# A change to a kernel

A Trainium2 kernel in raw Bass. Each change is traced through the code before it is run; then its result is given, and at the end why.

## The inputs

From the reference program:

~~~python
kernel_name = 'mk_adj_resnorm_d1_adj_r2_04b736'
_drawn_inputs = setup_inputs
def setup_inputs(seed: int=0):
    np.random.seed(seed)
    _w = jnp.asarray
    def _rec_inputs():
        import jax
        import jax.numpy as jnp
        _gk = jax.random.key(seed)
        x = 7.22e-05 + 1 * jax.random.normal(jax.random.fold_in(_gk, 1), (16, 512, 256), jnp.float32)
        _w = (1.0 + jnp.arange(512, dtype=jnp.float32)) ** (-0.5)
        _w = _w / _w.mean()
        _pij = jnp.clip(0.00390625 * _w[:, None] * _w[None, :], 0.0, 1.0)
        _a = jax.random.uniform(jax.random.fold_in(_gk, 2), (512, 512)) < _pij
        _a = jnp.logical_or(_a, jnp.swapaxes(_a, -1, -2))
        _a = jnp.logical_or(_a, jnp.eye(512, dtype=bool))
        _af = _a.astype(jnp.float32)
        _af = _af * jax.random.uniform(jax.random.fold_in(_gk, 3), (512, 512), jnp.float32, 0.05, 0.00390622)
        adj = _af
        return (x, adj)
    x, adj = _rec_inputs()
    def _L0_gnn_setup():
        import jax, jax.numpy as jnp
        import numpy as np
        B, N, D, T = (64, 128, 256, 3)
        def _lin(v, W, b):
            return jnp.einsum('...i,oi->...o', v, W) + b
        key = jax.random.key(seed)
        ks = jax.random.split(key, 12)
        s2 = 1.0 / np.sqrt(2 * D)
        s1 = 1.0 / np.sqrt(D)
        return {'x': jax.random.normal(ks[0], (B, N, D), jnp.float32), 'in_mat': jax.random.uniform(ks[1], (N, N), jnp.float32) / N, 'out_mat': jax.random.uniform(ks[2], (N, N), jnp.float32) / N, 'w3_w': jax.random.normal(ks[3], (D, 2 * D), jnp.float32) * s2, 'w3_b': jnp.zeros((D,), jnp.float32), 'u3_w': jax.random.normal(ks[4], (D, D), jnp.float32) * s1, 'u3_b': jnp.zeros((D,), jnp.float32), 'w4_w': jax.random.normal(ks[5], (D, 2 * D), jnp.float32) * s2, 'w4_b': jnp.zeros((D,), jnp.float32), 'w5_w': jax.random.normal(ks[6], (D, 2 * D), jnp.float32) * s2, 'w5_b': jnp.zeros((D,), jnp.float32), 'u5_w': jax.random.normal(ks[7], (D, D), jnp.float32) * s1, 'u5_b': jnp.zeros((D,), jnp.float32)}
    _L0_gnn_all = _L0_gnn_setup()
    _L0_gnn_in = {k: v for k, v in _L0_gnn_all.items() if k in ('w3_w', 'w3_b', 'u3_w', 'u3_b', 'w4_w', 'w4_b', 'w5_w', 'w5_b', 'u5_w', 'u5_b')}
    del _L0_gnn_all
    return {'x': x, 'adj': adj, 'L0_gnn_w3_w': _L0_gnn_in['w3_w'], 'L0_gnn_w3_b': _L0_gnn_in['w3_b'], 'L0_gnn_u3_w': _L0_gnn_in['u3_w'], 'L0_gnn_u3_b': _L0_gnn_in['u3_b'], 'L0_gnn_w4_w': _L0_gnn_in['w4_w'], 'L0_gnn_w4_b': _L0_gnn_in['w4_b'], 'L0_gnn_w5_w': _L0_gnn_in['w5_w'], 'L0_gnn_w5_b': _L0_gnn_in['w5_b'], 'L0_gnn_u5_w': _L0_gnn_in['u5_w'], 'L0_gnn_u5_b': _L0_gnn_in['u5_b']}
def setup_inputs(seed=0):
    import zlib
    import numpy as np
    out = dict(_drawn_inputs(seed))
    spreads = {'L0_gnn_w3_b': (0.0, 0.462),
     'L0_gnn_u3_b': (0.0, 0.409),
     'L0_gnn_w4_b': (0.0, 0.8),
     'L0_gnn_w5_b': (0.0, 0.1),
     'L0_gnn_u5_b': (0.0, 0.1)}
    factors = {'L0_gnn_w3_w': 3.969, 'L0_gnn_w4_w': 8.0}
    for name, (base, spread) in spreads.items():
        noise = np.random.default_rng([zlib.crc32(name.encode()), seed]).standard_normal(out[name].shape)
        drawn = base * np.exp(spread * noise) if base else spread * noise
        out[name] = jnp.asarray(drawn.astype(out[name].dtype))
    for name, factor in factors.items():
        out[name] = (out[name] * factor).astype(out[name].dtype)
    return out
~~~

## The kernel

This version passes the check below. Parts that the changes do not touch are left out, as marked.

~~~python
from contextlib import ExitStack
import concourse.bass as bass
from concourse import mybir
def gated_graph_steps_kernel(nc: bass.Bass, x, adj, w3_w, w3_b, u3_w, u3_b, w4_w, w4_b,
                             w5_w, w5_b, u5_w, u5_b, out):
    F32 = mybir.dt.float32
    F32R = mybir.dt.float32r
    ALU = mybir.AluOpType
    ACT = mybir.ActivationFunctionType
    P = 128
    B, N, D = x.shape
    STEPS = 3
    SLOTS = 2
    PAIRS = B // SLOTS
    UNITS = STEPS * SLOTS
    NT = N // P
    DT = D // P
    HALVES = 2
    EPS = 1e-5
    WARM_UPS = 9
    LAST_STEP = UNITS - SLOTS
    NORMALISED_IN = (1, 2)
    QUAD = 32
    QUADS = P // QUAD
    MOVES = QUADS
    assert NT == QUADS and DT == HALVES and N == 512 and PAIRS >= 3
    def half(p, k, j):
        return 2 * UNITS * p + (2 * k + j + 1)
    def part(p, s, j):
        return 2 * SLOTS * p + (2 * s + j + 1)
    def once(p, s):
        return SLOTS * p + (s + 1)
    def summed(p, s, t):
        return SLOTS * NT * p + (NT * s + t + 1)
    def stored(p):
        return 16 * (p + 1)
    def moved(p, k):
        return 16 * MOVES * STEPS * p + 16 * MOVES * (k // SLOTS + 1)
    def x_moved(p):
        return 16 * MOVES * (p + 1)
    ctx = ExitStack()
    with ctx:
        def sb(name, shape, dt=F32):
            return ctx.enter_context(nc.sbuf_tensor(name, shape, dt))
        def sem(name):
            return ctx.enter_context(nc.semaphore(name))
        WEIGHTS = ("u3", "w4", "w3", "w5", "u5")
        BIASES = ("w3", "w4", "w5", "u3", "u5")
        ROW = 2048
        RESERVED = 16512
        def pair_of(name, shape, dt):
            return [sb(f"{name}{s}", shape, dt) for s in range(SLOTS)]
        sb("to_row", [P, (-RESERVED % ROW) // 4])
        adjT_hi = sb("adjT_hi", [P, NT, N], F32R)
        adjT_lo = sb("adjT_lo", [P, NT, N], F32R)
        wT_hi = {w: sb(f"{w}T_hi", [P, DT, D], F32R) for w in WEIGHTS}
        wT_lo = {w: sb(f"{w}T_lo", [P, DT, D], F32R) for w in WEIGHTS}
        nat_hi = pair_of("nat_hi", [P, NT * D], F32R)
        nat_lo = pair_of("nat_lo", [P, NT * D], F32R)
        hT_hi = pair_of("hT_hi", [P, DT, N], F32R)
        hT_lo = pair_of("hT_lo", [P, DT, N], F32R)
# ... lines 62 to 65 left out
        ident = sb("ident", [P, P])
# ... lines 67 to 75 left out
        x_in = pair_of("x_in", [P, NT, D], F32)
# ... lines 77 to 81 left out
        hT = pair_of("hT", [P, DT, N], F32)
# ... lines 83 to 98 left out
        w_nat = {**w_sum, "u3": w_in["u3"], "u5": w_in["u5"]}
        banks = [ctx.enter_context(nc.psum_tensor(f"bank{i}", [P, N], F32)) for i in range(8)]
        row_bank, a_bank, gate_bank, v_bank = banks[0:2], banks[2:4], banks[4:6], banks[6:8]
        CHUNKS = 2
        WIDE = N // CHUNKS
        CHUNK_TILES = NT // CHUNKS
        chunk_bank = [v_bank, a_bank]
        tile_bank = row_bank + gate_bank
        PREP = [("adj", 0, 4), ("adj", 1, 5), ("adj", 2, 6), ("adj", 3, 7),
                ("u3", 0, 4), ("w4", 0, 5), ("u5", 0, 2), ("w3", 0, 6), ("w5", 0, 7)]
        SPLIT = {what: q + 1 for q, (what, i, bank) in enumerate(PREP)}
        x_loaded = [sem(f"x_loaded{s}") for s in range(SLOTS)]
        x_mixed_loaded = [sem(f"x_mixed_loaded{s}") for s in range(SLOTS)]
        x_kept = [sem(f"x_kept{s}") for s in range(SLOTS)]
        hT_moved = [sem(f"hT_moved{s}") for s in range(SLOTS)]
        nat_moved = [sem(f"nat_moved{s}") for s in range(SLOTS)]
        xT_moved = [sem(f"xT_moved{s}") for s in range(SLOTS)]
        y_stored = [sem(f"y_stored{s}") for s in range(SLOTS)]
        adj_loaded = [sem(f"adj_loaded{j}") for j in range(HALVES)]
        w_loaded = {w: sem(f"{w}_loaded") for w in WEIGHTS}
        bias_loaded = sem("bias_loaded")
        prep_done = sem("prep_done")
        x_transposed = sem("x_transposed")
        r_done = sem("r_done")
        z_done = sem("z_done")
        v_done = sem("v_done")
        last_v_done = sem("last_v_done")
        a_done = sem("a_done")
# ... lines 127 to 136 left out
        h_hi_ready = sem("h_hi_ready")
        nat_hi_ready = sem("nat_hi_ready")
# ... lines 139 to 141 left out
        first_hT_ready = sem("first_hT_ready")
# ... lines 143 to 151 left out
        h_lo_ready = sem("h_lo_ready")
        nat_lo_ready = sem("nat_lo_ready")
        a_lo_ready = sem("a_lo_ready")
# ... lines 155 to 168 left out
        scratch_ready = sem("scratch_ready")
# ... lines 170 to 174 left out
        x_rows = x.rearrange("b (t p) d -> b p t d", p=P)
        x_mixed_rows = x.rearrange("b (p t) d -> b p t d", p=P)
        out_rows = out.rearrange("b (t p) d -> b p t d", p=P)
        HALF = NT * D // HALVES
        def flat_half(t, j):
            return t[:, j * HALF:(j + 1) * HALF]
        def by_quads(t, j):
            return t[:, :].rearrange("p (c a i) -> p a c i", a=QUADS, i=QUAD)[:, 2 * j:2 * j + 2]
        def nat_half(t, j):
            return t[:, :].rearrange("p (a c i) -> p a c i", a=QUADS, i=QUAD)[:, 2 * j:2 * j + 2]
        def residual_rows(s, t):
            h_rows = nat[s][:, :].rearrange("p (a t d i) -> p t d a i", a=QUADS, t=NT, d=DT)
            x_row, y_row = (n[s][:, t, :].rearrange("p (d a i) -> p d a i", d=DT, a=QUADS)
                            for n in (x_res, y))
            return y_row, h_rows[:, t], x_row
        def last_row(s, t):
            h_row = nat[s][:, :].rearrange("p (a t x) -> p t a x", a=QUADS, t=NT)[:, t]
            parts = nat[s][:, :].rearrange("p (a t d i) -> p t d a i", a=QUADS, t=NT, d=DT)[:, t]
            return h_row, parts, y[s][:, t, :].rearrange("p (d a i) -> p d a i", d=DT, a=QUADS)
        def last_tile(t):
            return tile_bank[t][:, 0:D]
        def flat(t):
            return t[:, :, :].rearrange("p t d -> p (t d)")
        block = ctx.enter_context(nc.Block())
        @block.sync
        def _(sp):
            def move_h(p, k, quads=range(QUADS)):
                s = k % SLOTS
                sp.wait_ge(h_blocks_ready, half(p, k, 1))
                for a in quads:
                    sp.dma_start(nat[s][:, a * D:(a + 1) * D],
                                 h_blocks[s][a * QUAD:(a + 1) * QUAD, :].rearrange("j (b x) -> j b x", b=QUADS)
                                 ).then_inc(nat_moved[s], 16)
            def move_x(p, s):
                sp.wait_ge(x_blocks_ready, part(p, s, 1))
                for q in range(QUADS):
                    sp.dma_start(hT[s][:, :, q * P:(q + 1) * P],
                                 x_blocks[s][q * QUAD:(q + 1) * QUAD, :].rearrange("i (a d n) -> i a d n",
                                                                                  a=QUADS, d=DT)
                                 ).then_inc(hT_moved[s], 16)
            adj_rows = adj.rearrange("(t p) m -> p t m", p=P)
            columns = N // HALVES
            sp.dma_start(adj_in[:, :, 0:columns], adj_rows[:, :, 0:columns]).then_inc(adj_loaded[0], 16)
            sp.dma_start(x_in[0][:, :, :], x_rows[0]).then_inc(x_loaded[0], 16)
            sp.dma_start(adj_in[:, :, columns:N], adj_rows[:, :, columns:N]).then_inc(adj_loaded[1], 16)
            for w, src in (("u3", u3_w), ("w4", w4_w), ("w3", w3_w), ("w5", w5_w), ("u5", u5_w)):
                sp.dma_start(w_in[w][:, :, :], src.rearrange("(t p) i -> p t i", p=P)).then_inc(w_loaded[w], 16)
            sp.dma_start(x_in[1][:, :, :], x_rows[1]).then_inc(x_loaded[1], 16)
            sp.dma_start(x_mixed[1][:, :, :], x_mixed_rows[1]).then_inc(x_mixed_loaded[1], 16)
            move_x(0, 1)
            def move_last_x(p, s):
                sp.wait_ge(x_blocks_ready, part(p, 1, 1))
                for q in range(QUADS):
                    sp.dma_start(xT[s][:, :, q * P:(q + 1) * P],
                                 x_blocks[s][q * QUAD:(q + 1) * QUAD, :].rearrange("i (a d n) -> i a d n",
                                                                                  a=QUADS, d=DT)
                                 ).then_inc(xT_moved[s], 16)
            def store(p, s):
                sp.wait_ge(y_ready, once(p, s))
                sp.dma_start(out_rows[SLOTS * p + s], y[s][:, :, :]).then_inc(y_stored[s], 16)
            def pair(p, first, last):
                for k in range(UNITS - 1 if last else UNITS):
                    move_h(p, k, range(QUADS // 2) if last and k == LAST_STEP else range(QUADS))
                    if k < SLOTS and last:
                        move_last_x(p, k)
                    if k == 0 and not last:
                        if not first:
                            sp.wait_ge(y_summed, summed(p - 1, 1, NT - 1))
                        for s in range(SLOTS):
                            sp.wait_ge(x_loaded[s], 16 * p + 16)
                            sp.dma_start(x_res[s][:, :, :], x_in[s][:, :, :]).then_inc(x_kept[s], 16)
                    if k >= LAST_STEP and not last:
                        move_x(p + 1, k % SLOTS)
                    if k < LAST_STEP and not last:
                        if k == 0:
                            sp.wait_ge(nat_lo_ready, half(p, 1, 1))
                            sp.wait_ge(x_blocks_ready, part(p, 1, 1))
                            for s in range(SLOTS):
                                sp.wait_ge(x_kept[s], 16 * p + 16)
                        s = k % SLOTS
                        row = SLOTS * p + (SLOTS + s)
                        if k < SLOTS:
                            sp.dma_start(x_mixed[s][:, :, :], x_mixed_rows[row]).then_inc(x_mixed_loaded[s], 16)
                        else:
                            sp.dma_start(x_in[s][:, :, :], x_rows[row]).then_inc(x_loaded[s], 16)
                    if k in NORMALISED_IN and not first:
                        store(p - 1, NORMALISED_IN.index(k))
# ... lines 262 to 264 left out
            pair(PAIRS - 1, False, True)
            sp.wait_ge(last_y0_ready, NT)
            sp.dma_start(out_rows[B - 2], y[0][:, :, :]).then_inc(y_stored[0], 16)
            for c in range(CHUNKS):
                t = c * CHUNK_TILES
                sp.wait_ge(last_y_ready, c + 1)
                sp.dma_start(out_rows[B - 1][:, t, :], y[1][:, t, :]).then_inc(y_stored[1], 16)
            sp.wait_ge(y_stored[0], stored(PAIRS))
            sp.wait_ge(y_stored[1], stored(PAIRS) + 16 * (NT - 1))
        @block.gpsimd
        def _(pool):
            nc.gpsimd.memset(table_scratch[:, :], 0.0).then_inc(scratch_ready, 1)
            pool.sem_inc(x_mixed_loaded[0], 16)
            pool.sem_inc(x_blocks_ready, HALVES)
# ... lines 279 to 291 left out
            def inverse_deviation(p, s):
                pool.wait_ge(var_ready, once(p, s))
                nc.gpsimd.tensor_tensor(rstd[s][:, :], var_eps[s][:, :], minus_half[:, :],
                                        ALU.pow).then_inc(rstd_ready, 1)
# ... lines 296 to 305 left out
        def _(pe):
            def product(out, w_hi, w_lo, m_hi, m_lo, first, last, onto=False):
                nc.tensor.matmul(out, w_hi, m_hi, start=first, stop=False, skip_group_check=onto)
                nc.tensor.matmul(out, w_hi, m_lo, start=False, stop=False, skip_group_check=onto)
                return nc.tensor.matmul(out, w_lo, m_hi, start=False, stop=last, skip_group_check=onto)
            def weigh(bank, w, j, m_hi, m_lo, first=True, last=True, onto=False):
                for d in range(DT):
                    cols = slice(j * P, (j + 1) * P)
                    done = product(bank[:, :], wT_hi[w][:, d, cols], wT_lo[w][:, d, cols], m_hi[:, d, :], m_lo[:, d, :],
                                   first and d == 0, last and d == DT - 1, onto)
                return done
            def weigh_chunk(c, w, j, m_hi, m_lo, first, last):
                columns = slice(c * WIDE, (c + 1) * WIDE)
                out = chunk_bank[c][j][:, 0:WIDE]
                for d in range(DT):
                    cols = slice(j * P, (j + 1) * P)
                    done = product(out, wT_hi[w][:, d, cols], wT_lo[w][:, d, cols], m_hi[:, d, columns],
                                   m_lo[:, d, columns], first and d == 0, last and d == DT - 1)
                return done
            def last_candidate(p):
                k = UNITS - 1
                pe.wait_ge(v_ready, half(p, k - 1, 1))
                for c in range(CHUNKS):
                    for j in range(HALVES):
                        weigh_chunk(c, "w5", j, aT_hi, aT_lo, True, False)
                    if c == 0:
                        pe.wait_ge(rh_lo_ready, half(p, k, 1))
                    for j in range(HALVES):
                        weigh_chunk(c, "u5", j, rh_hi, rh_lo, False, True).then_inc(last_v_done, 1)
            def last_rows(p):
                pe.wait_ge(z_ready, half(p, UNITS - 1, 1))
                for c in range(CHUNKS):
                    for j in range(HALVES):
                        pe.wait_ge(last_h_ready, HALVES * c + j + 1)
                        for t in range(c * CHUNK_TILES, (c + 1) * CHUNK_TILES):
                            done = nc.tensor.transpose(last_tile(t)[:, j * P:(j + 1) * P],
                                                       hT[1][:, j, t * P:(t + 1) * P], ident[:, :])
                            if j == 1:
                                done.then_inc(last_transposed, 1)
            def first_rows(n, t, j):
                return n[0][:, t * D + j * P:t * D + (j + 1) * P]
            def first_high(t):
                pe.wait_ge(prep_hi, t + 1)
                pe.wait_ge(nat_hi_ready, half(0, 0, t // (NT // HALVES)))
                for j in range(HALVES):
                    nc.tensor.matmul(a_bank[j][:, :], first_rows(nat_hi, t, j), adjT_hi[:, t, :],
                                     start=t == 0, stop=False)
            def first_low(t, j):
                pe.wait_ge(prep_lo, t + 1)
                nc.tensor.matmul(a_bank[j][:, :], first_rows(nat_hi, t, j), adjT_lo[:, t, :],
                                 start=False, stop=False)
                pe.wait_ge(nat_lo_ready, half(0, 0, t // (NT // HALVES)))
                return nc.tensor.matmul(a_bank[j][:, :], first_rows(nat_lo, t, j), adjT_hi[:, t, :],
                                        start=False, stop=t == NT - 1)
            def adjacency(p, k, j):
                s = k % SLOTS
                for t in range(NT):
                    if j == 0 and t == 0:
                        pe.wait_ge(nat_lo_ready, half(p, k, 1))
                    hi, lo = (n[s][:, t * D + j * P:t * D + (j + 1) * P] for n in (nat_hi, nat_lo))
                    done = product(a_bank[j][:, :], hi, lo, adjT_hi[:, t, :], adjT_lo[:, t, :], t == 0, t == NT - 1)
                done.then_inc(a_done, 1)
            def prepare(q):
                what, i, bank = PREP[q]
                if what == "adj":
                    tiles = [adj_in[:, t, i * P:(i + 1) * P] for t in range(NT)]
                else:
                    tiles = [w_nat[what][:, t, d * P:(d + 1) * P] for d in range(DT) for t in range(DT)]
                for n, tile in enumerate(tiles):
                    done = nc.tensor.transpose(banks[bank][:, n * P:(n + 1) * P], tile, ident[:, :])
                done.then_inc(prep_done, 1)
            pe.wait_ge(warm_ready, 1)
            for _ in range(WARM_UPS):
                nc.tensor.matmul(v_bank[0][:, 0:P], warm[:, :], warm[:, :])
            pe.wait_ge(ident_ready, 1)
            pe.wait_ge(adj_loaded[0], 16)
            for q in range(NT // HALVES):
                prepare(q)
            pe.wait_ge(x_loaded[0], 16)
            for j in range(HALVES):
                for t in range(NT):
                    done = nc.tensor.transpose(row_bank[j][:, t * P:(t + 1) * P],
                                               x_in[0][:, t, j * P:(j + 1) * P], ident[:, :])
                done.then_inc(x_transposed, 1)
            for t in range(NT // HALVES):
                first_high(t)
            for j in range(HALVES):
                first_low(0, j)
            pe.wait_ge(adj_loaded[1], 16)
            for q in range(NT // HALVES, NT):
                prepare(q)
            for j in range(HALVES):
                first_low(1, j)
            for t in range(NT // HALVES, NT):
                first_high(t)
            for j in range(HALVES):
                for t in range(NT // HALVES, NT):
                    done = first_low(t, j)
                done.then_inc(a_done, 1)
            for q in range(NT, len(PREP)):
                w = PREP[q][0]
                if w in w_sum:
                    pe.wait_ge(w_added, 1 + list(w_sum).index(w))
                else:
                    pe.wait_ge(w_loaded[w], 16)
                if w == "u5":
                    pe.wait_ge(a_lo_ready, half(0, 0, 0))
                prepare(q)
            pe.wait_ge(prep_lo, SPLIT["u3"])
            def pair(p, last):
                for k in range(UNITS):
                    s = k % SLOTS
                    pe.wait_ge(h_lo_ready, half(p, k, 1))
                    if k > 0:
                        pe.wait_ge(z_ready, half(p, k - 1, 1))
                    for j in range(HALVES):
                        if k == 0 and j == 1:
                            pe.wait_ge(prep_lo, SPLIT["w4"])
                        weigh(gate_bank[j], "u3", j, hT_hi[s], hT_lo[s], last=False)
                    pe.wait_ge(a_lo_ready, half(p, k, 1))
                    for j in range(HALVES):
                        weigh(gate_bank[j], "w4", j, aT_hi, aT_lo, first=False).then_inc(r_done, 1)
                    if k == 0:
                        pe.wait_ge(prep_lo, len(PREP))
                    for j in range(HALVES):
                        pe.wait_ge(r_ready, half(p, k, j))
                        weigh(gate_bank[j], "w3", j, aT_hi, aT_lo, first=False, onto=True).then_inc(z_done, 1)
                    if last and k == UNITS - 1:
                        last_candidate(p)
                        continue
                    if k > 0:
                        pe.wait_ge(v_ready, half(p, k - 1, 1))
                    for j in range(HALVES):
                        weigh(v_bank[j], "w5", j, aT_hi, aT_lo, last=False)
                    pe.wait_ge(rh_lo_ready, half(p, k, 1))
                    for j in range(HALVES):
                        weigh(v_bank[j], "u5", j, rh_hi, rh_lo, first=False).then_inc(v_done, 1)
                    for j in range(HALVES):
                        adjacency(p, k + 1, j)
                if last:
                    last_rows(p)
                else:
                    pe.wait_ge(z_ready, half(p, UNITS - 1, 1))
                    pe.wait_ge(v_ready, half(p, UNITS - 1, 1))
            with pe.Fori(0, PAIRS - 1) as p:
                pair(p, False)
            pair(PAIRS - 1, True)
        @block.scalar
        def _(act):
            def state_hi(p, k, s, j):
                nc.scalar.copy(hT_hi[s][:, j, :], hT[s][:, j, :]).then_inc(h_hi_ready, 1)
            def x_state_hi(p, s):
                act.wait_ge(hT_moved[s], x_moved(p))
                for j in range(HALVES):
                    state_hi(p, s, s, j)
            def new_rows(p, s, halves=range(HALVES)):
                act.wait_ge(x_loaded[s], 16 * p + 16)
                for j in halves:
                    nc.scalar.copy(flat_half(nat_hi[s], j), flat_half(flat(x_in[s]), j)).then_inc(nat_hi_ready, 1)
            def a_high(p, k, j):
                act.wait_ge(a_done, half(p, k, j))
                nc.scalar.copy(aT_hi[:, j, :], a_bank[j][:, :]).then_inc(a_hi_ready, 1)
            def load_table():
                nc.scalar.activation(table_scratch[:, :], table_scratch[:, :], ACT.Sigmoid)
            act.wait_ge(scratch_ready, 1)
            load_table()
            for q, (what, i, bank) in enumerate(PREP):
                if q == 1:
                    new_rows(0, 0, [0])
                if q == NT // HALVES:
                    new_rows(0, 0, [1])
                    for j in range(HALVES):
                        act.wait_ge(x_transposed, j + 1)
                        nc.scalar.copy(hT_hi[0][:, j, :], row_bank[j][:, :]).then_inc(h_hi_ready, 1)
                if what == "u3":
                    for j in range(HALVES):
                        nc.scalar.copy(hT[0][:, j, :], row_bank[j][:, :]).then_inc(first_hT_ready, 1)
                    a_high(0, 0, 0)
                    a_high(0, 0, 1)
                act.wait_ge(prep_done, q + 1)
                dst = adjT_hi[:, i, :] if what == "adj" else flat(wT_hi[what])
                nc.scalar.copy(dst, banks[bank][:, :]).then_inc(prep_hi, 1)
            act.wait_ge(prep_lo, len(PREP))
            def pair(p, last):
                def candidate(k):
                    for j in range(HALVES):
                        act.wait_ge(v_done, half(p, k, j))
                        nc.scalar.activation(v_sb[:, j, :], v_bank[j][:, :], ACT.Tanh,
                                             bias=bias[:, 2, j:j + 1]).then_inc(v_ready, 1)
                def last_rows_move(p, a):
                    act.wait_ge(h_blocks_ready, half(p, LAST_STEP, 1))
                    act.dma_start(nat[0][:, a * D:(a + 1) * D],
                                  h_blocks[0][a * QUAD:(a + 1) * QUAD, :].rearrange("j (b x) -> j b x", b=QUADS)
                                  ).then_inc(nat_moved[0], 16)
                def first_slot_scaled(p, tiles):
                    for t in tiles:
                        _, parts, y_row = last_row(0, t)
                        nc.scalar.activation(y_row, parts, ACT.Identity, scale=rstd[0][:, t:t + 1],
                                             bias=shift[0][:, t:t + 1]).then_inc(last_y0_ready, 1)
                def last_candidate(p):
                    for c in range(CHUNKS):
                        columns = slice(c * WIDE, (c + 1) * WIDE)
                        if c == 1:
                            act.wait_ge(y_stored[0], stored(p))
                            act.wait_ge(nat_moved[0], moved(p, LAST_STEP))
                            act.wait_ge(shift_ready[0], 1)
                            first_slot_scaled(p, range(NT - 1))
                        for j in range(HALVES):
                            act.wait_ge(last_v_done, HALVES * c + j + 1)
                            nc.scalar.activation(v_sb[:, j, columns], chunk_bank[c][j][:, 0:WIDE], ACT.Tanh,
                                                 bias=bias[:, 2, j:j + 1]).then_inc(last_v_ready, 1)
                    first_slot_scaled(p, [NT - 1])
                for k in range(UNITS):
                    s = k % SLOTS
                    if 0 < k <= LAST_STEP:
                        for j in range(HALVES):
                            act.wait_ge(h_ready, half(p, k - 1, j))
                            state_hi(p, k + 1, 1 - s, j)
                    elif k == 0:
# ... lines 525 to 575 left out
        def _(dve):
            def new_rows_low(p, s, halves=range(HALVES)):
                for j in halves:
                    dve.wait_ge(nat_hi_ready, half(p, s, j))
                    nc.vector.tensor_tensor(flat_half(nat_lo[s], j), flat_half(flat(x_in[s]), j),
                                            flat_half(nat_hi[s], j), ALU.subtract).then_inc(nat_lo_ready, 1)
            def transpose_x(p, s):
                dve.wait_ge(x_mixed_loaded[s], 16 * p + 16)
                for d in range(DT):
                    nc.vector.transpose(
                        x_blocks[s][:, :].rearrange("p (a d r t) -> p d a t r", a=QUADS, d=DT, t=NT)[:, d],
                        x_mixed[s][:, :, :].rearrange("p t (d i a) -> p d a t i", d=DT, a=QUADS)[:, d],
                    ).then_inc(x_blocks_ready, 1)
            def state_low(p, k, s):
                for j in range(HALVES):
                    dve.wait_ge(h_hi_ready, half(p, k, j))
                    nc.vector.tensor_tensor(hT_lo[s][:, j, :], hT[s][:, j, :], hT_hi[s][:, j, :],
                                            ALU.subtract).then_inc(h_lo_ready, 1)
            def a_low(p, k, j):
                dve.wait_ge(a_hi_ready, half(p, k, j))
                nc.vector.tensor_tensor(aT_lo[:, j, :], a_bank[j][:, :], aT_hi[:, j, :],
                                        ALU.subtract).then_inc(a_lo_ready, 1)
            def prepare_low(q):
                what, i, bank = PREP[q]
                hi, lo = (adjT_hi[:, i, :], adjT_lo[:, i, :]) if what == "adj" else \
                    (flat(wT_hi[what]), flat(wT_lo[what]))
                dve.wait_ge(prep_hi, q + 1)
                nc.vector.tensor_tensor(lo, banks[bank][:, :], hi, ALU.subtract).then_inc(prep_lo, 1)
            def add_difference():
                dve.wait_ge(w_loaded["w3"], 16)
                dve.wait_ge(w_added, 1)
                nc.vector.tensor_tensor(w_sum["w3"], w_in["w3"][:, :, 0:D], w_sum["w4"],
                                        ALU.subtract).then_inc(w3_part_ready, 1)
                dve.wait_ge(w3_part_ready, 1)
                nc.vector.tensor_tensor(w_sum["w3"], w_sum["w3"], w_in["w3"][:, :, D:2 * D],
                                        ALU.add).then_inc(w_added, 1)
            def add_weight_halves(w):
                dve.wait_ge(w_loaded[w], 16)
                nc.vector.tensor_tensor(w_sum[w], w_in[w][:, :, 0:D], w_in[w][:, :, D:2 * D],
                                        ALU.add).then_inc(w_added, 1)
            nc.vector.memset(warm[:, :], 0.0).then_inc(warm_ready, 1)
            for q in range(NT):
                if q in (1, 2):
                    new_rows_low(0, 0, [q - 1])
                if q == NT - 1:
                    add_weight_halves("w4")
                prepare_low(q)
            for j in range(HALVES):
                dve.wait_ge(h_hi_ready, half(0, 0, j))
                dve.wait_ge(first_hT_ready, j + 1)
                nc.vector.tensor_tensor(hT_lo[0][:, j, :], hT[0][:, j, :], hT_hi[0][:, j, :],
                                        ALU.subtract).then_inc(h_lo_ready, 1)
            add_difference()
            a_low(0, 0, 0)
            add_weight_halves("w5")
            prepare_low(NT)
            a_low(0, 0, 1)
            for q in range(NT + 1, len(PREP)):
                prepare_low(q)
            dve.wait_ge(bias_loaded, 16 * len(BIASES))
            for i, (a, b) in enumerate((("w3", "u3"), ("w4", "u3"), ("w5", "u5"))):
                nc.vector.tensor_tensor(bias[:, i, :], bias_in[:, BIASES.index(a), :],
                                        bias_in[:, BIASES.index(b), :], ALU.add).then_inc(bias_ready, 1)
            transpose_x(0, 1)
            dve.wait_ge(first_hT_ready, HALVES)
            def pair(p, first, last):
                def update(k, between=None, after=None):
                    s = k % SLOTS
                    def diff(j):
                        dve.wait_ge(v_ready, half(p, k, j))
                        nc.vector.tensor_tensor(change[:, j, :], v_sb[:, j, :], hT[s][:, j, :],
                                                ALU.subtract).then_inc(diff_ready, 1)
                    def gate(j):
                        dve.wait_ge(diff_ready, half(p, k, j))
                        dve.wait_ge(z_ready, half(p, k, j))
                        nc.vector.tensor_tensor(change[:, j, :], z_sb[:, j, :], change[:, j, :],
                                                ALU.mult).then_inc(change_ready, 1)
                    def add(j):
                        dve.wait_ge(change_ready, half(p, k, j))
                        old = hT[s]
                        if last and k == LAST_STEP:
                            dve.wait_ge(xh_ready[s], j + 1)
                            old = xT[s]
                        nc.vector.tensor_tensor(hT[s][:, j, :], old[:, j, :], change[:, j, :],
                                                ALU.add).then_inc(h_ready, 1)
                    def blocks(j):
                        dve.wait_ge(h_ready, half(p, k, j))
                        nc.vector.transpose(
                            h_blocks[s][:, :].rearrange("p (b t d i) -> p d b t i", b=QUADS, t=NT, d=DT)[:, j],
                            hT[s][:, j, :].rearrange("p (t j b) -> p b t j", t=NT, b=QUADS),
                        ).then_inc(h_blocks_ready, 1)
# ... lines 667 to 686 left out
                def residual(p, s):
                    dve.wait_ge(y_stored[s], stored(p))
                    dve.wait_ge(x_kept[s], 16 * p + 16)
                    dve.wait_ge(nat_moved[s], moved(p, LAST_STEP + s))
                    for t in range(NT):
                        nc.vector.tensor_tensor(*residual_rows(s, t), ALU.add).then_inc(y_summed, 1)
                def add_x(s):
                    dve.wait_ge(xT_moved[s], 16 * QUADS)
                    dve.wait_ge(h_ready, half(p, LAST_STEP - SLOTS + s, 1))
                    for j in range(HALVES):
                        nc.vector.tensor_tensor(xT[s][:, j, :], hT[s][:, j, :], xT[s][:, j, :],
                                                ALU.add).then_inc(xh_ready[s], 1)
                def shift_by_mean(s, tiles):
                    nc.vector.scalar_tensor_tensor(shift[s][:, tiles], moments[s][:, tiles, 0], -1.0,
                                                   rstd[s][:, tiles], ALU.mult, ALU.mult
                                                   ).then_inc(shift_ready[s], 1)
                def row_statistics(tiles):
                    dve.wait_ge(nat_moved[0], moved(p, LAST_STEP))
                    for t in tiles:
                        nc.vector.bn_stats(stats[0][:, t, :], last_row(0, t)[0])
                def last_unit():
                    k, s = UNITS - 1, 1
                    def share(j):
                        dve.wait_ge(z_ready, half(p, k, j))
                        nc.vector.tensor_tensor(rh[:, j, WIDE:N], z_sb[:, j, WIDE:N], hT[s][:, j, WIDE:N],
                                                ALU.mult).then_inc(last_share_ready, 1)
                    def keep(j):
                        dve.wait_ge(xh_ready[s], j + 1)
                        dve.wait_ge(last_share_ready, j + 1)
                        nc.vector.tensor_tensor(xT[s][:, j, WIDE:N], xT[s][:, j, WIDE:N], rh[:, j, WIDE:N],
                                                ALU.subtract).then_inc(last_kept, 1)
                    def diff(j):
                        dve.wait_ge(last_v_ready, j + 1)
                        nc.vector.tensor_tensor(change[:, j, 0:WIDE], v_sb[:, j, 0:WIDE],
                                                hT[s][:, j, 0:WIDE], ALU.subtract).then_inc(last_diff_ready, 1)
                    def gate(j):
                        dve.wait_ge(z_ready, half(p, k, j))
                        dve.wait_ge(last_diff_ready, j + 1)
                        nc.vector.tensor_tensor(change[:, j, 0:WIDE], z_sb[:, j, 0:WIDE],
                                                change[:, j, 0:WIDE], ALU.mult).then_inc(last_gated, 1)
                    def add(j):
                        dve.wait_ge(xh_ready[s], j + 1)
                        dve.wait_ge(last_gated, j + 1)
                        nc.vector.tensor_tensor(hT[s][:, j, 0:WIDE], xT[s][:, j, 0:WIDE], change[:, j, 0:WIDE],
                                                ALU.add).then_inc(last_h_ready, 1)
                    def gate_candidate(j):
                        dve.wait_ge(last_v_ready, HALVES + j + 1)
                        nc.vector.tensor_tensor(change[:, j, WIDE:N], z_sb[:, j, WIDE:N], v_sb[:, j, WIDE:N],
                                                ALU.mult).then_inc(last_gated, 1)
                    def add_candidate(j):
                        dve.wait_ge(last_kept, j + 1)
                        dve.wait_ge(last_gated, HALVES + j + 1)
                        nc.vector.tensor_tensor(hT[s][:, j, WIDE:N], xT[s][:, j, WIDE:N], change[:, j, WIDE:N],
                                                ALU.add).then_inc(last_h_ready, 1)
# ... lines 741 to 753 left out
                    def scale(c):
                        t = c * CHUNK_TILES
                        dve.wait_ge(last_rstd_ready, c + 1)
                        shift_by_mean(s, slice(t + 1, t + 2))
                        nc.vector.tensor_scalar(y[s][:, t, :], last_tile(t), moments[s][:, t, 0:1],
                                                rstd[s][:, t:t + 1], ALU.subtract, ALU.mult
                                                ).then_inc(last_y_ready, 1)
# ... lines 761 to 781 left out
                def variance(p, s):
                    dve.wait_ge(moments_ready, once(p, s))
                    nc.vector.tensor_scalar(var_eps[s][:, :], moments[s][:, :, 1], EPS, None,
                                            ALU.add).then_inc(var_ready, 1)
                def statistics(p, s):
                    for t in range(NT):
                        dve.wait_ge(y_summed, summed(p, s, t))
                        nc.vector.bn_stats(stats[s][:, t, :], y[s][:, t, :])
                    aggregate(p, s)
                def aggregate(p, s):
                    dve.drain()
                    for t in range(NT):
                        done = nc.vector.bn_aggr(moments[s][:, t, :], stats[s][:, t, :])
                    done.then_inc(moments_ready, 1)
                    variance(p, s)
                def normalise(p, s):
                    dve.wait_ge(rstd_ready, once(p, s))
                    for t in range(NT):
                        done = nc.vector.tensor_scalar(y[s][:, t, :], y[s][:, t, :], moments[s][:, t, 0:1],
                                                       rstd[s][:, t:t + 1], ALU.subtract, ALU.mult)
                    done.then_inc(y_ready, 1)
# ... lines 803 to 847 left out
_INS = ['x', 'adj', 'L0_gnn_w3_w', 'L0_gnn_w3_b', 'L0_gnn_u3_w', 'L0_gnn_u3_b', 'L0_gnn_w4_w', 'L0_gnn_w4_b',
        'L0_gnn_w5_w', 'L0_gnn_w5_b', 'L0_gnn_u5_w', 'L0_gnn_u5_b']
_OUTS = [((16, 512, 256), 'float32')]
def kernel(**inputs):
# ... lines 852 to 857 left out
    for name in _INS:
        a = _np.ascontiguousarray(inputs[name])
        arrays[f"in_{name}_dram"] = a
        args.append(nc.dram_tensor(f"in_{name}_dram", a.shape, _mybir.dt.from_np(a.dtype), kind="ExternalInput").ap())
    for i, (shape, dtype) in enumerate(_OUTS):
        dt = _mybir.dt.from_np(_np.dtype(dtype))
        args.append(nc.dram_tensor(f"out_{i}_dram", shape, dt, kind="ExternalOutput").ap())
# ... lines 865 to 868 left out
~~~

## The check

Each version is built for the chip and then run in the instruction-level simulator with its race detector on. The run must end, and the outputs must be finite and agree with the reference within bounds. A version can fail by a data race, a semaphore race, a deadlock, NaN or inf, wrong values, a read of memory that it has not written, or a refusal by the build. The simulator fills memory that was never written with NaN and refuses most reads of bytes that still belong to an earlier tile.

## Change 1, to the kernel above

~~~diff
--- before.py
+++ after.py
@@ -105,7 +105,7 @@
         chunk_bank = [v_bank, a_bank]
         tile_bank = row_bank + gate_bank
         PREP = [("adj", 0, 4), ("adj", 1, 5), ("adj", 2, 6), ("adj", 3, 7),
-                ("u3", 0, 4), ("w4", 0, 5), ("u5", 0, 2), ("w3", 0, 6), ("w5", 0, 7)]
+                ("u3", 0, 4), ("w4", 0, 5), ("w3", 0, 6), ("w5", 0, 7), ("u5", 0, 0)]
         SPLIT = {what: q + 1 for q, (what, i, bank) in enumerate(PREP)}
         x_loaded = [sem(f"x_loaded{s}") for s in range(SLOTS)]
         x_mixed_loaded = [sem(f"x_mixed_loaded{s}") for s in range(SLOTS)]
@@ -114,6 +114,7 @@
         nat_moved = [sem(f"nat_moved{s}") for s in range(SLOTS)]
         xT_moved = [sem(f"xT_moved{s}") for s in range(SLOTS)]
         y_stored = [sem(f"y_stored{s}") for s in range(SLOTS)]
+        first_rows_loaded = sem("first_rows_loaded")
         adj_loaded = [sem(f"adj_loaded{j}") for j in range(HALVES)]
         w_loaded = {w: sem(f"{w}_loaded") for w in WEIGHTS}
         bias_loaded = sem("bias_loaded")
@@ -215,7 +216,8 @@
             adj_rows = adj.rearrange("(t p) m -> p t m", p=P)
             columns = N // HALVES
             sp.dma_start(adj_in[:, :, 0:columns], adj_rows[:, :, 0:columns]).then_inc(adj_loaded[0], 16)
-            sp.dma_start(x_in[0][:, :, :], x_rows[0]).then_inc(x_loaded[0], 16)
+            for tiles, loaded in ((slice(0, NT // HALVES), first_rows_loaded), (slice(NT // HALVES, NT), x_loaded[0])):
+                sp.dma_start(x_in[0][:, tiles, :], x_rows[0][:, tiles, :]).then_inc(loaded, 16)
             sp.dma_start(adj_in[:, :, columns:N], adj_rows[:, :, columns:N]).then_inc(adj_loaded[1], 16)
             for w, src in (("u3", u3_w), ("w4", w4_w), ("w3", w3_w), ("w5", w5_w), ("u5", u5_w)):
                 sp.dma_start(w_in[w][:, :, :], src.rearrange("(t p) i -> p t i", p=P)).then_inc(w_loaded[w], 16)
@@ -240,6 +242,8 @@
                     if k == 0 and not last:
                         if not first:
                             sp.wait_ge(y_summed, summed(p - 1, 1, NT - 1))
+                        if first:
+                            sp.wait_ge(first_rows_loaded, 16)
                         for s in range(SLOTS):
                             sp.wait_ge(x_loaded[s], 16 * p + 16)
                             sp.dma_start(x_res[s][:, :, :], x_in[s][:, :, :]).then_inc(x_kept[s], 16)
@@ -350,13 +354,25 @@
                 for j in range(HALVES):
                     nc.tensor.matmul(a_bank[j][:, :], first_rows(nat_hi, t, j), adjT_hi[:, t, :],
                                      start=t == 0, stop=False)
-            def first_low(t, j):
+            def first_rows_low(t):
+                pe.wait_ge(nat_lo_ready, half(0, 0, t // (NT // HALVES)))
+                for j in range(HALVES):
+                    nc.tensor.matmul(a_bank[j][:, :], first_rows(nat_lo, t, j), adjT_hi[:, t, :],
+                                     start=False, stop=False)
+            def first_adj_low(t):
                 pe.wait_ge(prep_lo, t + 1)
-                nc.tensor.matmul(a_bank[j][:, :], first_rows(nat_hi, t, j), adjT_lo[:, t, :],
-                                 start=False, stop=False)
-                pe.wait_ge(nat_lo_ready, half(0, 0, t // (NT // HALVES)))
-                return nc.tensor.matmul(a_bank[j][:, :], first_rows(nat_lo, t, j), adjT_hi[:, t, :],
-                                        start=False, stop=t == NT - 1)
+                for j in range(HALVES):
+                    done = nc.tensor.matmul(a_bank[j][:, :], first_rows(nat_hi, t, j), adjT_lo[:, t, :],
+                                            start=False, stop=t == NT - 1)
+                    if t == NT - 1:
+                        done.then_inc(a_done, 1)
+            def first_transposed(tiles):
+                for j in range(HALVES):
+                    for t in tiles:
+                        done = nc.tensor.transpose(row_bank[j][:, t * P:(t + 1) * P],
+                                                   x_in[0][:, t, j * P:(j + 1) * P], ident[:, :])
+                    if tiles[-1] == NT - 1:
+                        done.then_inc(x_transposed, 1)
             def adjacency(p, k, j):
                 s = k % SLOTS
                 for t in range(NT):
@@ -378,39 +394,39 @@
             for _ in range(WARM_UPS):
                 nc.tensor.matmul(v_bank[0][:, 0:P], warm[:, :], warm[:, :])
             pe.wait_ge(ident_ready, 1)
-            pe.wait_ge(adj_loaded[0], 16)
-            for q in range(NT // HALVES):
-                prepare(q)
-            pe.wait_ge(x_loaded[0], 16)
-            for j in range(HALVES):
-                for t in range(NT):
-                    done = nc.tensor.transpose(row_bank[j][:, t * P:(t + 1) * P],
-                                               x_in[0][:, t, j * P:(j + 1) * P], ident[:, :])
-                done.then_inc(x_transposed, 1)
-            for t in range(NT // HALVES):
-                first_high(t)
-            for j in range(HALVES):
-                first_low(0, j)
-            pe.wait_ge(adj_loaded[1], 16)
-            for q in range(NT // HALVES, NT):
-                prepare(q)
-            for j in range(HALVES):
-                first_low(1, j)
-            for t in range(NT // HALVES, NT):
-                first_high(t)
-            for j in range(HALVES):
-                for t in range(NT // HALVES, NT):
-                    done = first_low(t, j)
-                done.then_inc(a_done, 1)
-            for q in range(NT, len(PREP)):
-                w = PREP[q][0]
+            def prepare_weight(w):
                 if w in w_sum:
                     pe.wait_ge(w_added, 1 + list(w_sum).index(w))
                 else:
                     pe.wait_ge(w_loaded[w], 16)
-                if w == "u5":
-                    pe.wait_ge(a_lo_ready, half(0, 0, 0))
-                prepare(q)
+                prepare(SPLIT[w] - 1)
+            pe.wait_ge(adj_loaded[0], 16)
+            prepare(0)
+            prepare(1)
+            pe.wait_ge(first_rows_loaded, 16)
+            first_transposed(range(NT // HALVES))
+            first_high(0)
+            first_adj_low(0)
+            first_rows_low(0)
+            first_high(1)
+            pe.wait_ge(x_loaded[0], 16)
+            first_transposed(range(NT // HALVES, NT))
+            first_adj_low(1)
+            first_rows_low(1)
+            pe.wait_ge(adj_loaded[1], 16)
+            prepare(2)
+            prepare(3)
+            prepare_weight("u3")
+            for t in range(NT // HALVES, NT):
+                first_high(t)
+                first_rows_low(t)
+            for t in range(NT // HALVES, NT):
+                first_adj_low(t)
+            for w in ("w4", "w3", "w5"):
+                prepare_weight(w)
+            pe.wait_ge(first_hT_ready, 1)
+            pe.wait_ge(h_lo_ready, 1)
+            prepare_weight("u5")
             pe.wait_ge(prep_lo, SPLIT["u3"])
             def pair(p, last):
                 for k in range(UNITS):
@@ -467,24 +483,33 @@
                 nc.scalar.copy(aT_hi[:, j, :], a_bank[j][:, :]).then_inc(a_hi_ready, 1)
             def load_table():
                 nc.scalar.activation(table_scratch[:, :], table_scratch[:, :], ACT.Sigmoid)
-            act.wait_ge(scratch_ready, 1)
-            load_table()
-            for q, (what, i, bank) in enumerate(PREP):
-                if q == 1:
-                    new_rows(0, 0, [0])
-                if q == NT // HALVES:
-                    new_rows(0, 0, [1])
-                    for j in range(HALVES):
-                        act.wait_ge(x_transposed, j + 1)
-                        nc.scalar.copy(hT_hi[0][:, j, :], row_bank[j][:, :]).then_inc(h_hi_ready, 1)
-                if what == "u3":
-                    for j in range(HALVES):
-                        nc.scalar.copy(hT[0][:, j, :], row_bank[j][:, :]).then_inc(first_hT_ready, 1)
-                    a_high(0, 0, 0)
-                    a_high(0, 0, 1)
+            def prepare_high(q):
+                what, i, bank = PREP[q]
                 act.wait_ge(prep_done, q + 1)
                 dst = adjT_hi[:, i, :] if what == "adj" else flat(wT_hi[what])
                 nc.scalar.copy(dst, banks[bank][:, :]).then_inc(prep_hi, 1)
+            def first_rows_high(j, loaded):
+                act.wait_ge(loaded, 16)
+                nc.scalar.copy(flat_half(nat_hi[0], j), flat_half(flat(x_in[0]), j)).then_inc(nat_hi_ready, 1)
+            act.wait_ge(scratch_ready, 1)
+            load_table()
+            prepare_high(0)
+            first_rows_high(0, first_rows_loaded)
+            prepare_high(1)
+            first_rows_high(1, x_loaded[0])
+            for j in range(HALVES):
+                act.wait_ge(x_transposed, j + 1)
+                nc.scalar.copy(hT_hi[0][:, j, :], row_bank[j][:, :]).then_inc(h_hi_ready, 1)
+            prepare_high(2)
+            prepare_high(3)
+            prepare_high(SPLIT["u3"] - 1)
+            for j in range(HALVES):
+                nc.scalar.copy(hT[0][:, j, :], row_bank[j][:, :]).then_inc(first_hT_ready, 1)
+            a_high(0, 0, 0)
+            prepare_high(SPLIT["w4"] - 1)
+            a_high(0, 0, 1)
+            for q in range(SPLIT["w4"], len(PREP)):
+                prepare_high(q)
             act.wait_ge(prep_lo, len(PREP))
             def pair(p, last):
                 def candidate(k):
@@ -614,23 +639,23 @@
                 nc.vector.tensor_tensor(w_sum[w], w_in[w][:, :, 0:D], w_in[w][:, :, D:2 * D],
                                         ALU.add).then_inc(w_added, 1)
             nc.vector.memset(warm[:, :], 0.0).then_inc(warm_ready, 1)
-            for q in range(NT):
-                if q in (1, 2):
-                    new_rows_low(0, 0, [q - 1])
-                if q == NT - 1:
-                    add_weight_halves("w4")
-                prepare_low(q)
+            for t in range(NT // HALVES):
+                prepare_low(t)
+                new_rows_low(0, 0, [t])
             for j in range(HALVES):
                 dve.wait_ge(h_hi_ready, half(0, 0, j))
-                dve.wait_ge(first_hT_ready, j + 1)
-                nc.vector.tensor_tensor(hT_lo[0][:, j, :], hT[0][:, j, :], hT_hi[0][:, j, :],
+                nc.vector.tensor_tensor(hT_lo[0][:, j, :], row_bank[j][:, :], hT_hi[0][:, j, :],
                                         ALU.subtract).then_inc(h_lo_ready, 1)
+            for t in range(NT // HALVES, NT):
+                prepare_low(t)
+            prepare_low(SPLIT["u3"] - 1)
+            add_weight_halves("w4")
             add_difference()
+            add_weight_halves("w5")
             a_low(0, 0, 0)
-            add_weight_halves("w5")
-            prepare_low(NT)
+            prepare_low(SPLIT["w4"] - 1)
             a_low(0, 0, 1)
-            for q in range(NT + 1, len(PREP)):
+            for q in range(SPLIT["w4"], len(PREP)):
                 prepare_low(q)
             dve.wait_ge(bias_loaded, 16 * len(BIASES))
             for i, (a, b) in enumerate((("w3", "u3"), ("w4", "u3"), ("w5", "u5"))):
~~~

### Trace

1. The hunks, in order:
   - `PREP`: u5 moves to the end and into bank 0. w3 stays in bank 6 and w5 in bank 7.
   - New semaphore `first_rows_loaded`.
   - SP: the load of `x_in[0]` splits into tiles 0-1 (`first_rows_loaded`) and tiles 2-3 (`x_loaded[0]`).
   - SP `pair`: one added wait when `first`.
   - PE helpers: `first_low` splits into `first_rows_low` and `first_adj_low`; `first_transposed` is new.
   - PE prologue is reordered, over banks 0-7.
   - ACT prologue is unrolled.
   - DVE prologue: `hT_lo[0]` now takes `row_bank[j]`; the weight sums move.

2. Load split. `slice(0, 2)` and `slice(2, 4)` cover the four tiles once. The `[128, 2, 256]` shapes match on both sides. Each semaphore gets 16 from one DMA, so `x_loaded[0]` is still 16 after the first load and `16 * p + 16` keeps its meaning. Each reader is to be covered by the right one:
   - `first_rows_high(0, first_rows_loaded)` reads elements 0-511, tiles 0-1.
   - `first_rows_high(1, x_loaded[0])` reads tiles 2-3.
   - PE transposes tiles 0-1 after `first_rows_loaded` and tiles 2-3 after `x_loaded[0]`.
   - DVE `new_rows_low` waits on `nat_hi_ready` 1 and then 2, which ACT raises after those loads.
   - SP's copy to `x_res[0]` reads all four tiles and has both waits in the first pair.

   All these reads are covered.

3. Does every term of the first adjacency product still arrive once? `first_high` runs for t=0,1,2,3, `first_adj_low` for 0,1,2,3 and `first_rows_low` for 0,1,2,3. Only t=0 of `first_high` has `start=True`, and it is the first write to banks 2 and 3. `stop` is set only in `first_adj_low(3)`, the last write to each bank. The transposes in between go to other banks, so no zero region of bank 2 or 3 is cleared. `a_done` gets 1 after j=0 and 2 after j=1, matching `half(0,0,0)=1` and `half(0,0,1)=2`.

4. `first_transposed`. The first call has `tiles[-1]` = 1 and increments nothing. The second has `tiles[-1]` = 3 and increments after each j, giving 1 and 2. ACT waits for `j + 1`. PE completes matmuls in program order, so 1 covers all four tiles in bank 0. ACT never reads bank 0 or 1 while these writes run.

5. Bank reuse by `prepare`.
   - u3 into bank 4: needs adj 0 read by ACT and DVE. `first_adj_low(0)` waited for `prep_lo` 1, and DVE's read follows `prep_hi` 1.
   - w4 into bank 5: `first_adj_low(1)` waited for `prep_lo` 2.
   - w3 into bank 6 and w5 into bank 7: `first_adj_low(2)` and `(3)` waited for 3 and 4.
   - u5 into bank 0: the readers are ACT's `hT_hi[0]` copy j=0, DVE's subtract j=0 and ACT's `hT[0]` copy j=0. `pe.wait_ge(first_hT_ready, 1)` closes ACT's two and `pe.wait_ge(h_lo_ready, 1)` closes DVE's.

   The removed wait on `a_lo_ready` guarded bank 2, which u5 no longer uses. The main loop's first `adjacency` follows `a_lo_ready` 2.

6. Numbering. `SPLIT` gives adj 4, u3 5, w4 6, w3 7, w5 8, u5 9. PE prepares in that order. ACT calls `prepare_high` with 0,1,2,3,4,5 and then 6,7,8. DVE does the same. DVE adds w4, w3, w5, so `w_added` reaches 1, 2, 3. The `w_sum` definition is left out, but that order was already the order of the sums.

7. Is there a cycle?
   - PE through `first_high(1)` needs `prep_hi` 2, `prep_lo` 1, `nat_hi` 1 and `nat_lo` 1. ACT gives its two without waiting for `x_transposed`, and DVE follows.
   - PE then transposes tiles 2-3, which frees ACT's `hT_hi` copies and then DVE's `hT_lo`.
   - PE issues adj 2, adj 3 and u3 with no wait on the later copies. ACT `prepare_high(2)` and `(3)` feed `first_high(2)` and `(3)`, and DVE gives `prep_lo` 3 and 4.
   - `a_done` frees `a_high`. DVE has given `w_added` 1 after `prep_hi` 5, so PE transposes w4. ACT gives `prep_hi` 6 after `a_hi` 1, the order in which DVE asks for them.
   - w3, w5 and u5 follow.

   Nobody waits on a later own step.

8. DVE's new operand is `row_bank[j][:, :]`, PSUM fp32 `[128,512]`, with `hT_hi` from SBUF. One PSUM tensor input is legal for VectorE. The bytes were written by the transposes; `h_hi_ready` j+1 follows `x_transposed` j+1. The values equal those that `hT[0]` later holds. `hT[0]` itself is first read by DVE after the kept `dve.wait_ge(first_hT_ready, HALVES)`.

9. Can ACT's later copy `nc.scalar.copy(hT[0][:, j, :], row_bank[j][:, :])` meet this DVE read in one bank? ACT waits only for `prep_done` 5. PE reaches that after `prep_lo` 2 and `nat_lo` 1, neither of which covers `h_lo_ready`. So no semaphore orders the two reads. The Trainium skill's PSUM page counts two engines reading one bank and quadrant at once as a collision, so this is a real hazard. In time, DVE makes its two reads directly after the `hT_hi` copies. ACT must first finish three `[128,512]` copies, `prepare_high(2)`, `(3)` and u3, behind PE transposes and a DMA. Two DVE subtracts are shorter than three ACT copies, so the reads should not overlap in a normal run. Bytes cannot change, because both are reads. Whether a detector counts unordered reads is not settled by the code.

10. Moved weight sums. The buffers behind `w_sum` are left out. The w4 sum moved later, before its reader's `w_added` 1. The w5 sum moved ahead of `a_low(0, 0, 0)` but still follows `prep_hi` 5, when all adj and u3 transposes are done. It waits for its load. No printed access conflicts.

11. Later reuse of `x_in[0]`: SP's reload waits for `nat_lo_ready` of slot 1 and `x_kept`, long after PE's transposes. The added semaphore is small against the 256 on the core, of which some are reserved.

12. Weighing. Arithmetic, counts and bank rewrites close, and no cycle appears. The riskiest new access is DVE's read of `row_bank[j]`. Its write side is closed by `pe.wait_ge(h_lo_ready, 1)` for bank 0 and by its `h_hi_ready` wait. The remaining exposure is the unordered pair of reads in step 9, which would show as a bank conflict if counted without regard to time. The forecast is a pass, with B as the alternative.

Verdict before the run: it passes the check (chance of passing: 66 in 100).

### Result

The version failed with a data race.

~~~text
PsumBankConflict: PSUM bank conflict (core 0): Activation READ(bank0) and the earlier DVE READ(bank0) both use PSUM bank 0, partitions 0-31, and nothing orders them: the earlier instruction is DVE instruction #6 and engine Activation is only synchronized with DVE instructions through #4.
Prior Instruction I-2049 : DVE TensorTensor wait:S[h_hi_ready]>=1 out=[dt.float32r@hT_lo0_set:[[1024, 128], [1, 512]]] in=[dt.float32@bank0_set:[[512, 128], [1, 512]], dt.float32r@hT_hi0_set:[[1024, 128], [1, 512]]] op=AluOpType.subtract  update:S[h_lo_ready]++1
Current Instruction I-1622 : ACT TensorCopy out=[dt.float32@hT0_set:[[1024, 128], [1, 512]]] in=[dt.float32@bank0_set:[[512, 128], [1, 512]]]  update:S[first_hT_ready]++1
~~~

## Trying a fix

Step 9 found this fault. The DVE subtract waiting for `h_hi_ready` 1 is instruction #6; ACT's copy into `hT[0]` is covered only through DVE #4. ACT must wait for `h_lo_ready` `j + 1` before each copy, which mends bank 1 as well and keeps DVE's early read.

~~~diff
--- before.py
+++ after.py
@@ -505,4 +505,5 @@
             prepare_high(SPLIT["u3"] - 1)
             for j in range(HALVES):
+                act.wait_ge(h_lo_ready, j + 1)
                 nc.scalar.copy(hT[0][:, j, :], row_bank[j][:, :]).then_inc(first_hT_ready, 1)
             a_high(0, 0, 0)
~~~

Each ACT copy now follows the DVE subtract on its bank. No cycle arises: those subtracts need only `h_hi_ready` and earlier DVE work fed by ACT's earlier copies. Later `h_lo_ready` increments come from DVE in order, after the counted ones. PE's waits before u5 still cover bank 0. What remains is a second fault hidden by the first, likely only in left-out lines such as the buffers behind `w_sum`, so a pass is expected. Chance of passing: 86 in 100.

The patched version passed the check.

The run confirms that one ACT wait per copy ends the conflict and uncovers no second fault; the patched version was not run on a chip. It cures the fault, giving up only overlap between each ACT copy and DVE's read of its bank. The wait also makes PE's `pe.wait_ge(h_lo_ready, 1)` redundant. DVE could instead wait for `first_hT_ready` before subtracting, but that would put the early read after ACT's copy.

## Why change 1 failed

The rule that decides the case is in the Trainium skill's PSUM page: two engines on one bank and quadrant need an order, reads against reads included. Before the change, DVE subtracted from `hT[0]` in SBUF after `first_hT_ready`, so it did not read `row_bank` there.

On a chip, harm needs the two reads to overlap in time. That page says such reads raise an error and return wrong data. The intervening ACT work makes overlap unlikely, and no run settles it.

The trace in hindsight. Step 9 found the exact pair and counted the orders correctly. It then let durations decide: "Two DVE subtracts are shorter than three ACT copies". A duration estimate is no ordering, and the step's own reading of the PSUM page already called this a hazard.

It also said that whether a detector counts unordered reads "is not settled by the code". The check's description runs a race detector and fails a version by a data race. Together with the page's inclusion of reads against reads, that was enough to forecast a failure. The step's reassurance that "Bytes cannot change, because both are reads" is also beside the point: the bank keeps its contents, but the page says that colliding readers mostly get wrong data.

Step 12 repeated the error by ranking the conflict as a mere alternative. Step 5 is sound for u5's write, but its `pe.wait_ge(h_lo_ready, 1)` orders PE only. The patched version passed with the same order supplied to ACT, and its run showed no other fault. The last sentence of step 4 holds only bank by bank: after `x_transposed` 1, ACT may read bank 0 while PE still writes bank 1, which is harmless.

To carry over. When a change moves an operand from an SBUF copy to the PSUM bank itself, list every other engine that touches that bank in the same 32-partition quadrants, readers too, and demand a semaphore path between each pair. An estimate of durations does not stand in for one.
